# A change to a kernel

A Trainium2 kernel in raw Bass. Each change is traced through the code before it is run; then its result is given, and at the end why.

## The inputs

The reference program's inputs, by name, type and shape:

~~~text
x: float32 [4, 256, 256]
ctx_512: float32 [4, 256, 64]
L0_attn_W_DKV_w: float32 [64, 256]
L0_attn_W_DKV_b: float32 [64]
L0_attn_W_UK_w: float32 [2048, 64]
L0_attn_W_UK_b: float32 [2048]
L0_attn_W_UV_w: float32 [2048, 64]
L0_attn_W_UV_b: float32 [2048]
L0_attn_W_KR_w: float32 [64, 128]
L0_attn_W_KR_b: float32 [64]
L0_attn_W_DQ_w: float32 [192, 256]
L0_attn_W_DQ_b: float32 [192]
L0_attn_W_UQ_w: float32 [2048, 192]
L0_attn_W_UQ_b: float32 [2048]
L0_attn_W_QR_w: float32 [64, 128]
L0_attn_W_QR_b: float32 [64]
L0_attn_W_O_w: float32 [256, 2048]
L0_attn_W_O_b: float32 [256]
L0_xattn_W_k: float32 [64, 64]
L0_xattn_b_k: float32 [64]
L0_xattn_ln_gamma: float32 [256]
L0_xattn_ln_beta: float32 [256]
L0_ffn_w_router: float32 [256]
L0_ffn_wq: float32 [256, 2048]
L0_ffn_bq: float32 [2048]
L0_ffn_wk: float32 [256, 1024]
L0_ffn_bk: float32 [1024]
L0_ffn_wv: float32 [256, 1024]
L0_ffn_bv: float32 [1024]
L0_ffn_wo: float32 [2048, 256]
L0_ffn_w_gate: float32 [256, 1024]
L0_ffn_w_up: float32 [256, 1024]
L0_ffn_w_down: float32 [1024, 256]
L0_ffn_ln1_w: float32 [256]
L0_ffn_ln2_w: float32 [256]
L1_attn_w_qkv: float32 [768, 256]
L1_attn_b_qkv: float32 [768]
L1_attn_w_out: float32 [256, 256]
L1_attn_b_out: float32 [256]
L1_xattn_Wq: float32 [256, 256]
L1_xattn_Wkv_expand: float32 [512, 64]
L1_xattn_Wout: float32 [256, 256]
L1_ffn_gate_weight: float32 [28, 256]
L1_ffn_w_gate: float32 [28, 256, 176]
L1_ffn_w_up: float32 [28, 256, 176]
L1_ffn_w_down: float32 [28, 176, 256]
~~~

## The kernel

This version passes the check below. Parts that the changes do not touch are left out, as marked.

~~~python
import itertools
from collections import namedtuple
from contextlib import ExitStack
import numpy as np
import concourse.bass as bass
from concourse import mybir
F32 = mybir.dt.float32
BF16 = mybir.dt.bfloat16
F32R = mybir.dt.float32r
ALU = mybir.AluOpType
ACT = mybir.ActivationFunctionType
X = mybir.AxisListType.X
NEG = -1.0e30
NCH = 39
# ... lines 15 to 20 stand in the diff
Fill = namedtuple("Fill", "t full free k f")
class Chain:
    def __init__(self, sem):
        self.sem, self.n = sem, 0
    def mark(self, ins):
        ins.then_inc(self.sem, 1)
        self.n += 1
class Plan:
    def __init__(self):
        self.seq, self.fills = [], {}
        self.k, self.f = [0] * 8, [0] * 8
    def add(self, name, *args, banks=(), told=True):
        self.seq.append((name, args))
        mine = []
        for b in banks:
            mine.append((b, self.k[b], self.f[b]))
            self.k[b] += 1
# ... lines 38 to 44 stand in the diff
    p = Plan()
    add = p.add
# ... lines 47 to 68 left out
        for hf in range(2):
# ... lines 70 to 143 left out
    for hf in range(2):
# ... lines 145 to 157 left out
    def l1a_out(b):
        add("ao_t", b, banks=[1])
        yield
# ... lines 161 to 193 stand in the diff
                add("m1", t + 1, (2, 3))
# ... lines 195 to 211 stand in the diff
            yield
# ... lines 213 to 250 left out
    def l1x(bs, extra_):
        heads = [(b, h) for b in bs for h in range(16)]
        asked = []
        def extra():
            if extra_ and next(extra_[0], "end") == "end":
                extra_.pop(0)
        def ask():
            for b in bs:
                if b not in asked and b in x3:
                    asked.append(b)
                    extra_.append(x_pre(b))
        for i in range(len(heads) + 5):
            if i < len(heads):
                b = heads[i][0]
                while b not in preq:
                    ask()
                    extra()
                    yield
            if 2 <= i <= len(heads) + 1:
                b, h = heads[i - 2]
                add("xt", 16 * b + h, banks=[x_bank(b)[2]])
            if i >= 5:
                b, h = heads[i - 5]
                add("xpv", 16 * b + h, banks=[x_bank(b)[3]])
                if h == 15:
                    if b + 2 < 4:
                        extra_.append(x_kv(b + 2))
                    extra_.append(x_end(b))
                    extra_.append(router(b))
            if i < len(heads):
                b, h = heads[i]
                add("xs", 16 * b + h, banks=[x_bank(b)[(16 * b + h) % 2]])
                if i % 16 >= 4:
                    ask()
            yield
            if extra_:
                extra()
                yield
    def moe(hf):
        n0 = hf * NCH
        for c in range(NCH + LAG):
            if c < NCH:
                n = n0 + c
                if n + 1 < 2 * NCH:
# ... lines 295 to 301 stand in the diff
                if n == n0:
                    add("y0", hf, banks=[2, 3], told=False)
                add("dn", n)
                if n == n0 + NCH - 1:
                    add("out", hf)
            yield
    def drive(main, side, ratio):
        due = 0.0
        for _ in main:
            due += ratio
            while side is not None and due >= 1.0:
                due -= 1.0
                if next(side, "end") == "end":
                    side = None
        return side
    side = None
# ... lines 318 to 324 stand in the diff
        next(side)
# ... lines 326 to 343 stand in the diff
    return p
def program(nc, D):
    ctx = ExitStack()
    with ctx:
        P = plan()
        sems = {}
        def sem(name):
            if name not in sems:
                sems[name] = ctx.enter_context(nc.semaphore(name))
            return sems[name]
        def sb(name, shape, dt=F32):
            return ctx.enter_context(nc.sbuf_tensor(name, shape, dt))
        B = [ctx.enter_context(nc.psum_tensor(f"B{i}", [128, 512], F32)) for i in range(8)]
        full = [sem(f"bank{i}_full") for i in range(8)]
        free = [sem(f"bank{i}_free") for i in range(8)]
        def fills(name, *args):
            return [Fill(B[b], full[b], free[b], k, f) for b, k, f in P.fills[(name, *args)]]
        def fill(name, *args):
            return fills(name, *args)[0]
        x = sb("x", [128, 8, 256])
        xh = sb("xh", [128, 8, 256])
# ... lines 365 to 372 stand in the diff
        zb = sb("zb", [1, 512], BF16)
        st = sb("st", [128, 8, 6])
        mv = sb("mv", [128, 8, 2])
        rs = sb("rs", [128, 8])
        r1_base = (nc.sbuf_base + 31) // 32 * 32
        R1 = sb("R1", [128, 9248])
        r2_base = (nc.sbuf_base + 31) // 32 * 32
        R2 = sb("R2", [128, 13120])
        def view(R, off, *shape, parts=128):
            n = int(np.prod(shape))
            v = R[0:parts, off:off + n]
            if len(shape) == 2:
                v = v.rearrange("p (a b) -> p a b", b=shape[1])
            elif len(shape) == 3:
                v = v.rearrange("p (a b c) -> p a b c", b=shape[1], c=shape[2])
            return v
        class Carve:
            def __init__(self, R, size, at=0):
                self.R, self.size, self.at = R, size, at
            def __call__(self, *shape, parts=128):
                v = view(self.R, self.at, *shape, parts=parts)
                self.at += int(np.prod(shape))
                assert self.at <= self.size, self.at
                return v
        c1 = Carve(R1, 9248)
        wuq, wuk, wuv, wot = c1(16, 193), c1(16, 65), c1(16, 64), c1(16, 256)
# ... lines 399 to 411 stand in the diff
        bqkv = sb("bqkv", [128, 4096])
        fwo_base = (nc.sbuf_base + 31) // 32 * 32
        fwo = sb("fwo", [128, 16, 256])
        fgu_base = (nc.sbuf_base + 31) // 32 * 32
# ... lines 416 to 422 stand in the diff
        w1q = fg[:, 0:1536].rearrange("p (a b) -> p a b", a=2)
        b1q = fg[:, 1536:2304]
        w1o = fg[:, 2304:2816].rearrange("p (a b) -> p a b", a=2)
        b1o = fg[:, 2816:3072]
        xq = sb("xq", [128, 2, 4, 128])
        xk = sb("xk", [64, 4, 128])
# ... lines 429 to 435 stand in the diff
        cq0, cq1 = c2(1024), c2(1024, parts=65)
# ... lines 437 to 453 left out
        sx = c3(8, 6)
# ... lines 455 to 461 stand in the diff
            r = []
            for k in "hl":
                r.append(nc.alloc_sbuf_tensor_at(name + k, [128, *shape], F32R, offset=at))
# ... lines 465 to 485 left out
        PTf = rp[:, 0:16, :]
# ... lines 487 to 493 stand in the diff
        Sel = qkT[:, 0:8, :]
# ... lines 495 to 502 stand in the diff
        tmp = Pf.rearrange("p a b -> p (a b)")
        r1_at = r1_base
        def over_r1(name, *shape):
            nonlocal r1_at
            t = nc.alloc_sbuf_tensor_at(name, [128, *shape], F32R, offset=r1_at)
            r1_at += 4 * int(np.prod(shape))
            assert r1_at <= r1_base + 4 * 9248
# ... lines 510 to 517 stand in the diff
        ul_ = [over_r1(f"ul{i}", 512) for i in range(2)]
        dh_ = [over_r1(f"dh{i}", 256) for i in range(4)]
# ... lines 520 to 526 stand in the diff
        Sx = [sT(256) for _ in range(2)]
# ... lines 528 to 543 left out
        r30 = [c2(30) for _ in range(2)]
# ... lines 545 to 552 stand in the diff
        def pv4(buf, i, order):
            v = buf[:, i * 1024:(i + 1) * 1024]
            if order == "hgd":
                return v.rearrange("p (h g d) -> p h g d", g=16, d=16)
            return v.rearrange("p (g h d) -> p g h d", h=16, d=16)
        block = ctx.enter_context(nc.Block())
        @block.sync
        def _(e):
            def load(group, out, name):
                e.dma_start(out, D[name]).then_inc(sem("d_" + group), 16)
            load("i", ident[:, :], "ident")
            for b in range(4):
                e.dma_start(x[:, 2 * b:2 * b + 2, :], D["x"][:, 2 * b:2 * b + 2, :]).then_inc(sem(f"d_x{b}"), 16)
            load("s", wuq, "wuq")
            load("s", wuk, "wuk")
# ... lines 568 to 581 stand in the diff
            def ld_wqkv():
# ... lines 583 to 597 left out
            def ld_l1():
                u = fills("gu", 1)[1]
                e.wait_ge(u.full, u.f + 1)
                for name, dst in (("w1q", w1q), ("b1q", b1q), ("w1o", w1o), ("b1o", b1o), ("xv", xv), ("xo", xo)):
                    load("m", dst, name)
# ... lines 603 to 609 stand in the diff
                if half == 0:
                    return
                b, c = divmod(t, 2)
# ... lines 613 to 616 left out
                if c == 1:
                    src = D["scr"][b].rearrange("(q h) (m l) d -> (h m) q (l d)", q=2, l=16)
# ... lines 619 to 621 left out
# ... lines 622 to 627 stand in the diff
                    fetch(n + NR)
            def out(hf):
                for q in range(2):
                    t0 = 4 * hf + 2 * q
                    u = fills("y0", hf)[q]
# ... lines 633 to 639 stand in the diff
            e.wait_ge(sem("d_out"), 64)
        @block.tensor
        def _(e):
            def mm(out, l, r, start, stop):
                return e.matmul(out, l, r, start=start, stop=stop, skip_group_check=True)
# ... lines 645 to 648 left out
            def tr(out, a, idt=None):
                return e.transpose(out, a, ident[:, :] if idt is None else idt)
            def room(u):
                if u.k:
                    e.wait_ge(u.free, u.k)
# ... lines 654 to 662 left out
            def lat_mm(hf, i):
# ... lines 664 to 666 left out
                if i == 0:
                    if hf == 0:
                        e.wait_ge(sem("d_c"), 64)
# ... lines 670 to 723 left out
            def kvT_(hf):
                u = fill("kvT", hf)
# ... lines 726 to 737 stand in the diff
# ... lines 738 to 838 left out
            def pick():
                u0, u1, u2 = fills("pick")
                for c in range(2):
                    a = mm(u0.t[0:4, c * 128:c * 128 + 128], scf[:, 5 * c:5 * c + 34:11], ident[:, :], True, True)
                a.then_inc(u0.full, 1)
                e.wait_ge(sem("mask"), 1)
                for c in range(2):
# ... lines 846 to 853 stand in the diff
                for t in range(8):
                    e.wait_ge(sem("sel"), t + 1)
                    a = mm(u3.t[:, 0:256], Sel[:, t, :], xh[:, t, :], t == 0, t == 7)
# ... lines 857 to 973 left out
            def a_mm(t):
# ... lines 975 to 988 left out
            def sums(t, half):
# ... lines 990 to 1003 stand in the diff
# ... lines 1004 to 1028 left out
            def pair_tr(u, b, name):
                room(u)
                for i in range(2):
# ... lines 1032 to 1038 stand in the diff
            def xp_q(b, g):
# ... lines 1040 to 1108 left out
            def rt_g(b):
# ... lines 1110 to 1115 left out
                        a = mm(u.t[:, s * 32:s * 32 + 28], xT[:, k, t * 128:t * 128 + 128], gt[:, k, :], k == 0, k == 1)
# ... lines 1117 to 1127 stand in the diff
                s = n % 2
                u = fill("up0", n)
                if c == 0:
                    e.wait_ge(sem("xTl"), 2 * hf + 2)
                e.wait_ge(sem("ul"), n + 1)
                room(u)
                for k in range(2):
                    js = slice(2 * k * 128, 2 * k * 128 + 128)
                    a = three(u.t[:, :], (uh_[s][:, js], ul_[s][:, js]), (xTh[hf][:, k, :], xTl[hf][:, k, :]), k == 0, k == 1)
                a.then_inc(u.full, 1)
# ... lines 1138 to 1156 stand in the diff
                    mm(u.t[:, :], zb[0:1, 0:128], zb[0:1, :], True, False)
# ... lines 1158 to 1180 left out
        def _(e):
# ... lines 1182 to 1192 left out
            def ln_stat(tiles):
                for t in tiles:
# ... lines 1195 to 1204 stand in the diff
# ... lines 1205 to 1208 left out
            def lat_mm(hf, i):
                u = fill("lat_mm", hf, i)
                cs_ = slice(hf * 512, hf * 512 + 512)
                if i == 0:
                    e.wait_ge(sem("cks_hi"), hf + 1)
                    e.scalar_tensor_tensor(out=cks[1][:, cs_], in0=u.t[:, :], scalar=cols[:, 0:1], in1=cks[0][:, cs_],
                                           op0=ALU.add, op1=ALU.subtract).then_inc(u.free, 1)
# ... lines 1216 to 1221 left out
            def lat_ckn(hf):
# ... lines 1223 to 1229 stand in the diff
                n = (128, 65)[c]
                src = u.t[0:n, 0:260].rearrange("p (h c) -> p h c", h=4)
                dst = [m[0:n, 2 * g:2 * g + 2, :].rearrange("p a (h c) -> p (a h) c", h=2) for m in (M0, M1)[c]]
                e.wait_ge(sem("M_hi"), 2 * g + c + 1)
                e.tensor_tensor(dst[1], src[:, :, 0:64], dst[0], ALU.subtract).then_inc(u.free, 1)
            def Uw(p):
                u = fill("U", p)
                e.wait_ge(sem("U_hi"), p + 1)
                e.tensor_tensor(U[1][:, p, :], u.t[:, 0:256], U[0][:, p, :], ALU.subtract).then_inc(u.free, 1)
# ... lines 1239 to 1346 left out
            def x0_sc(b):
                for ic in range(2):
# ... lines 1349 to 1352 left out
                    elif ic == 0:
# ... lines 1354 to 1360 stand in the diff
            def rest(k):
                e.drain().then_inc(sem("rest"), 1)
                e.wait_ge(sem("rest"), 4 * (k + 1))
# ... lines 1364 to 1380 stand in the diff
                e.wait_ge(u2.full, u2.f + 1)
                for b in range(4):
                    a = e.scalar_tensor_tensor(out=cT[:, :, b], in0=u2.t[:, b:8:4], scalar=float(32 * b), in1=mT[:, :, b],
                                               op0=ALU.add, op1=ALU.mult)
                    if b < 3:
                        own.mark(a)
# ... lines 1387 to 1393 stand in the diff
                e.wait_ge(u3.full, u3.f + 1)
                e.tensor_copy(xs, u3.t[:, 0:256]).then_inc(u3.free, 1)
            def rms(k):
                u = fill(f"rms{k}")
                src, col, ln_col = ((xs, 3, 3), (xs1, 4, 5))[k - 1]
                e.wait_ge(sem("sq"), k)
# ... lines 1400 to 1402 left out
                e.tensor_scalar(xn, src, sm[:, col:col + 1], None, ALU.mult).then_inc(sem("xn"), 1)
# ... lines 1404 to 1408 left out
            def rms1():
# ... lines 1410 to 1412 left out
                e.tensor_reduce(sm[:, 0:1], u5.t[:, 0:4], X, ALU.add).then_inc(u5.free, 1)
# ... lines 1414 to 1422 left out
            def rot(i, h0):
# ... lines 1424 to 1427 left out
                src = qkv[:, h0 * 128:(h0 + 4) * 128].rearrange("p (h d) -> p h d", d=128)
# ... lines 1429 to 1508 left out
                    e.wait_ge(sem("m2g"), 2 * t - 2)
                    e.wait_ge(sem("m2v"), 2 * t - 2)
# ... lines 1511 to 1523 left out
            def r1(t, i):
                if i % 2:
                    e.wait_ge(own.sem, at_["m1", t, i])
# ... lines 1527 to 1529 left out
                e.tensor_reduce(Sv, pv4(pr, i, "hgd"), X, ALU.add).then_inc(sem("r1"), 1)
            def sm1(t):
                s = t % 2
                Sv = Sx[s].rearrange("p (h g) -> p h g", g=16)
                e.wait_ge(sem("r1"), 4 * t + 4)
                own.mark(e.tensor_reduce(ms[s], Sv, X, ALU.max))
                again()
                e.tensor_tensor(Sv, Sv, ms[s].rearrange("p (h o) -> p h o", o=1).to_broadcast([128, 16, 16]),
                                ALU.subtract).then_inc(sem("a_s"), 1)
            def sm2(t):
# ... lines 1540 to 1546 left out
                e.tensor_tensor(Sv, Sv, ms[s].rearrange("p (h o) -> p h o", o=1).to_broadcast([128, 16, 16]),
                                ALU.mult).then_inc(sem("a_p"), 1)
            def m2(t, i, j):
# ... lines 1550 to 1558 stand in the diff
                e.wait_ge(u.full, u.f + 1)
# ... lines 1560 to 1564 left out
            def xp_stat(b):
# ... lines 1566 to 1572 stand in the diff
                e.wait_ge(u.full, u.f + 1)
# ... lines 1574 to 1579 left out
                e.tensor_scalar(mxx[m][:, 2:4], mxx[m][:, 0:2], -SX, None, ALU.mult).then_inc(sem("x_nm"), 1)
# ... lines 1581 to 1593 left out
            def xe_t(b, qc):
                u = fill("xe_t", b, qc)
                src = u.t[:, :].rearrange("p (h d) -> p h d", d=32)
# ... lines 1597 to 1602 left out
                e.tensor_tensor(Ox[:, qc, :].rearrange("p (h d) -> p h d", d=16), src[:, :, 0:16],
                                rcx[:, qc, :].rearrange("p (h o) -> p h o", o=1).to_broadcast([128, 16, 16]),
                                ALU.mult).then_inc(u.free, 1)
# ... lines 1606 to 1610 left out
            def rt_stat(b):
                u = fill("xe_m", b)
# ... lines 1613 to 1619 stand in the diff
                for s in range(2):
                    e.tensor_reduce(rr[s][:, 0:1], u.t[:, s * 32:s * 32 + 28], X, ALU.max, negate=True).then_inc(sem("rt_m"), 1)
            def rt_k(b):
                u = fill("rt_g", b)
                got = [None, None]
                def step(s, ins):
                    own.mark(ins)
                    got[s] = own.n
                def after(s):
                    e.wait_ge(own.sem, got[s])
# ... lines 1630 to 1648 left out
                for s in range(2):
                    after(s)
                    step(s, e.tensor_scalar(rr[s][:, 3:4], rr[s][:, 3:4], 1e-20, None, ALU.add))
                for s in range(2):
# ... lines 1653 to 1680 stand in the diff
                    e.wait_ge(sem("th"), n + 1)
# ... lines 1682 to 1688 stand in the diff
                if n < NCH:
                    a = e.scalar_tensor_tensor(out=th, in0=th, scalar=0.5, in1=u.t[:, :], op0=ALU.mult, op1=ALU.mult)
# ... lines 1691 to 1699 stand in the diff
                for q in range(2):
                    t0 = 4 * hf + 2 * q
# ... lines 1702 to 1716 left out
        def _(e):
            own = Chain(sem("act"))
            def copy(out, a):
# ... lines 1720 to 1729 stand in the diff
# ... lines 1730 to 1732 left out
            def lat_mm(hf, i):
# ... lines 1734 to 1736 left out
                src, col = u.t[0:rows, :], cols[0:rows, i:i + 1]
                e.wait_ge(u.full, u.f + 1)
                if i == 0:
                    e.activation(cks[0][:, cs_], src, ACT.Identity, bias=col).then_inc(sem("cks_hi"), 1)
                else:
                    e.activation((cq0, cq1)[i - 1][0:rows, cs_], src, ACT.Identity, bias=col).then_inc(u.free, 1)
            def M(g, c):
                u = fill("M", g, c)
                n = (128, 65)[c]
                src = u.t[0:n, 0:260].rearrange("p (h c) -> p h c", h=4)
# ... lines 1747 to 1749 left out
                copy(dst, src[:, :, 0:64]).then_inc(sem("M_hi"), 1)
# ... lines 1751 to 1806 left out
            def x0_exp(b):
                for ic in range(2):
                    t = 2 * b + ic
                    e.wait_ge(sem("x0_max"), t + 1)
                    e.activation(eX[ic], z[ic], ACT.Exp, bias=rx[:, t, 2:3], scale=1.0,
                                 accum_out=rx[:, t, 3:4]).then_inc(sem("x0_exp"), 1)
# ... lines 1813 to 1815 left out
            def gather():
                u4 = fills("gather")[1]
                e.wait_ge(u4.full, u4.f + 1)
                copy(cs[:, 0:128], u4.t[:, 0:128]).then_inc(u4.free, 1)
# ... lines 1820 to 1826 stand in the diff
                e.wait_ge(u5.free, u5.k + 1)
                e.activation(sm[:, 1:2], sm[:, 0:1], ACT.Tanh, scale=0.5).then_inc(sem("gate_t"), 1)
# ... lines 1829 to 1837 left out
            def fS(g):
# ... lines 1839 to 1844 left out
                for hh in range(4):
                    h = 4 * g + hh
                    a = e.activation(Pf[:, h, :], sv[:, hh, :], ACT.Exp, bias=mxf[:, 1, h:h + 1], scale=SF,
                                     accum_out=mxf[:, 2, h:h + 1])
# ... lines 1849 to 1872 left out
                    e.wait_ge(sem("sums"), 4 * t + 4)
# ... lines 1874 to 1939 left out
            def rt_tr(b):
                hf, c0 = divmod(b, 2)
                u = fill("rt_tr", b)
                src = u.t[:, :].rearrange("p (c n) -> p c n", c=2)
                e.wait_ge(u.full, u.f + 1)
                copy(xT[:, :, b * 256:b * 256 + 256], src).then_inc(sem("rt_x"), 1)
                copy(xTh[hf][:, :, c0 * 256:c0 * 256 + 256], src).then_inc(u.free, 1)
                e.wait_ge(u.free, u.k + 1)
                e.sem_inc(sem("rt_x"), 1)
            def rt_g(b):
# ... lines 1950 to 1953 left out
                for s in range(2):
                    a = e.activation(p30[s][:, 0:28], u.t[:, s * 32:s * 32 + 28], ACT.Exp, bias=rr[s][:, 0:1], scale=1.0,
                                     accum_out=rr[s][:, 1:2])
                a.then_inc(u.free, 1)
            def split(n):
# ... lines 1959 to 1965 stand in the diff
                    e.wait_ge(w.full, w.f + 1)
                else:
# ... lines 1968 to 1972 left out
            def up0(n):
                u, th = fill("up0", n), thb[n % 2]
# ... lines 1975 to 1977 left out
                if n < NCH:
                    e.activation(th, u.t[:, :], ACT.Tanh, scale=0.5).then_inc(sem("th"), 1)
# ... lines 1980 to 1987 stand in the diff
# ... lines 1988 to 1997 left out
        def _(e):
# ... lines 1999 to 2062 left out
            def l1_init():
# ... lines 2064 to 2074 left out
            def m1(t, ii):
# ... lines 2076 to 2081 left out
                if t:
                    e.wait_ge(sem("r1"), 4 * t - 1 + i // 2)
                e.tensor_tensor(pv4(pr, i, "hgd"), q3[:, 4 * i:4 * i + 4].to_broadcast(SH), k3, ALU.mult).then_inc(sem("m1g"), 1)
            def m2(t, i, j):
# ... lines 2086 to 2094 stand in the diff
                e.wait_ge(sem("rt_x"), 2 * b + 2)
                e.tensor_tensor(xTl[hf][:, :, hs], xT[:, :, b * 256:b * 256 + 256], xTh[hf][:, :, hs],
                                ALU.subtract).then_inc(sem("xTl"), 1)
            def split(n):
                s, r, d = n % 2, ring[n % NR], n % 4
                e.wait_ge(sem("uh"), n + 1)
                e.tensor_tensor(ul_[s][:, :], r[:, 0:512], uh_[s][:, :], ALU.subtract).then_inc(sem("ul"), 1)
                e.wait_ge(sem("dh"), n + 1)
                e.tensor_tensor(dl_[d][:, :], r[:, 512:768], dh_[d][:, :], ALU.subtract).then_inc(sem("dl"), 1)
            def up1(n):
                m = n % 3
                e.wait_ge(sem("hh"), n + 1)
                e.tensor_tensor(hl_[m][:, :], thb[n % 2], hh_[m][:, :], ALU.subtract).then_inc(sem("hl"), 1)
# ... lines 2108 to 2117 left out
def lay(inp):
# ... lines 2119 to 2151 left out
    bf = mybir.dt.np(BF16)
# ... lines 2153 to 2171 left out
    d["xq"] = pad(i["L1_xattn_Wq"].T).reshape(2, 128, 4, 128).transpose(1, 0, 2, 3)
    d["xk"] = pad(i["L1_xattn_Wkv_expand"][0:256].T)
# ... lines 2174 to 2183 stand in the diff
        full = np.zeros((NCH * 128, 2, 128), f)
        full[0:4928] = a
        full = full.reshape(NCH, 128, 2, 128).transpose(0, 3, 2, 1)
        w.reshape(NCH, 128, 6, 128)[:, :, u, :] = full[:, :, 0]
        w.reshape(NCH, 128, 6, 128)[:, :, 2 + u, :] = full[:, :, 1]
    w[0:4928, 512:768] = i["L1_ffn_w_down"].reshape(4928, 256)
    d["wmo"] = w.reshape(NCH, 128, 768)
# ... lines 2191 to 2196 stand in the diff
    from concourse.bass_utils import run_bass_kernel_spmd as _run
    nc = _bacc.Bacc("TRN2", target_bir_lowering=False, num_devices=1)
    arrays, D = {}, {}
    for name, a in lay(inputs).items():
        arrays[f"in_{name}"] = a
        D[name] = nc.dram_tensor(f"in_{name}", a.shape, mybir.dt.from_np(a.dtype), kind="ExternalInput").ap()
# ... lines 2203 to 2207 left out
~~~

## The check

Each version is built for the chip and then run in the instruction-level simulator with its race detector on. The run must end, and the outputs must be finite and agree with the reference within bounds. A version can fail by a data race, a semaphore race, a deadlock, NaN or inf, wrong values, a read of memory that it has not written, or a refusal by the build. The simulator fills memory that was never written with NaN and refuses most reads of bytes that still belong to an earlier tile.

## Change 1, to the kernel above

~~~diff
--- before.py
+++ after.py
@@ -15,6 +15,7 @@
 NP = 32
 NR = 2
 LAG = 2
+RATIO = 1.45
 SA = float(128) ** -0.5
 SF = float(128) ** -0.5
 SX = 0.25
@@ -38,7 +39,11 @@
             self.f[b] += told
         self.fills[(name, *args)] = mine
 def x_bank(b):
-    return (2, 3, 4, 5, 6) if b < 3 else (0, 0, 1, 7, 1)
+    return (2, 3, 4, 5, 6) if b < 2 else (6, 7, 0, 1, 1)
+def segments(c):
+    r0, r1 = c * 128, min(c * 128 + 128, 28 * 176)
+    cuts = [r0] + [r for r in range(0, r1, 176) if r > r0] + [r1]
+    return [(a - r0, z - r0, a // 176) for a, z in zip(cuts, cuts[1:])]
 def late_bank(b):
     return 6 if b < 2 else 1
 def plan():
@@ -161,33 +166,33 @@
         add("ao_m", b, banks=[1])
         x3.add(b)
         yield
-    def l1a():
-        add("a_mm", 0, banks=[1, 7])
-        add("a_add", 0)
-        yield
-        add("m1", 0, (0, 1))
-        add("m1", 0, (2, 3))
-        yield
-        for t in range(8):
-            nx = t + 1 < 8
+    def l1a(t0, t1):
+        add("a_mm", t0, banks=[1, 7])
+        add("a_add", t0)
+        yield
+        add("m1", t0, (0, 1))
+        add("m1", t0, (2, 3))
+        yield
+        for t in range(t0, t1):
+            nx = t + 1 < t1
             add("r1", t, 1)
             if nx:
                 add("a_mm", t + 1, banks=[1, 7])
             yield
             add("r1", t, 3)
-            if t:
-                add("sum", t - 1, 0, banks=[0], told=False)
+            if t > t0:
+                add("m2", t - 1, 3, 2)
             yield
-            if nx:
-                add("a_add", t + 1)
             add("r1", t, 0)
+            if t > t0:
+                add("sum", t - 1, 1)
             yield
             add("r1", t, 2)
             yield
             add("sm1", t)
+            if nx:
+                add("a_add", t + 1)
             yield
-            if t:
-                add("sum", t - 1, 1)
             if nx:
                 add("m1", t + 1, (0, 1))
                 yield
@@ -195,17 +200,17 @@
                 yield
             add("sm2", t)
             yield
-            for i, j in ((1, 0), (3, 2)):
-                add("m2", t, i, j)
-                yield
-            if t % 2 == 0 and t:
+            add("m2", t, 1, 0)
+            add("sum", t, 0, banks=[0], told=False)
+            yield
+            if t % 2 == 0 and t > t0:
                 yield from l1a_out(t // 2 - 1)
-        add("sum", 7, 0, banks=[0], told=False)
-        yield
-        add("sum", 7, 1)
+        add("m2", t1 - 1, 3, 2)
+        yield
+        add("sum", t1 - 1, 1)
         for _ in range(5):
             yield
-        yield from l1a_out(3)
+        yield from l1a_out(t1 // 2 - 1)
     def x_kv(b):
         for g in range(3):
             add("x_kv", b, g, banks=[6])
@@ -295,7 +300,7 @@
                     add("split", n + 1)
                 add("up0", n, banks=[4])
                 yield
-                add("up1", n, banks=[5, 6])
+                add("up1", n, banks=[5])
                 yield
             if c >= LAG:
                 n = n0 + c - LAG
@@ -318,7 +323,7 @@
     for t in range(8):
         add("l1_tr", t, banks=[2 + t % 4])
         if t == 1:
-            side = l1a()
+            side = l1a(0, 4)
             next(side)
     kv = [x_kv(0), x_kv(1)]
     while 0 not in x3:
@@ -326,18 +331,20 @@
         if kv and next(kv[0], "end") == "end":
             kv.pop(0)
     extra_ = []
-    side = drive(l1x((0, 1, 2), extra_), side, 0.95)
+    side = drive(l1x((0, 1), extra_), side, 0.95)
     for _ in side or ():
         pass
     while 1 not in cwc:
         if next(extra_[0], "end") == "end":
             extra_.pop(0)
+    add("cw0")
     add("split", 0)
     def second():
-        yield from l1x((3,), extra_)
+        yield from l1a(4, 8)
+        yield from l1x((2, 3), extra_)
         while extra_:
             yield from extra_.pop(0)
-    side = drive(moe(0), second(), 0.5)
+    side = drive(moe(0), second(), RATIO)
     for _ in side or ():
         pass
     drive(moe(1), None, 0)
@@ -365,8 +372,6 @@
         xT = sb("xT", [128, 2, 1024])
         ctxT = sb("ctxT", [65, 1024])
         ident = sb("ident", [128, 128])
-        utri = sb("utri", [128, 128])
-        iota1 = sb("iota1", [128, 128])
         identb = sb("identb", [128, 128], BF16)
         negm = sb("negm", [128, 4, 128], BF16)
         ones = sb("ones", [128, 128])
@@ -399,13 +404,12 @@
         wqkv = view(R1, 0, 2, 4096)
         buv = sb("buv", [128, 16])[:, :]
         bo = sb("bo", [1, 256])[:, :]
-        wdkv = sb("wdkv", [128, 2, 128])
-        wdq = sb("wdq", [128, 2, 192])
+        r3 = Carve(sb("R3", [128, 2436]), 2436)
+        wdkv, wdq, rope, nT = r3(2, 128), r3(2, 192), r3(2, 128), r3(2, 128)
+        wrb, junk, utri, iota1 = r3(256), r3(256), r3(128), r3(128)
+        cs, bkvb, wk1, wk4 = r3(132), r3(64), r3(64, parts=65), r3(256, parts=4)
         cols = sb("cols", [128, 8])
-        bkvb = sb("bkvb", [128, 64])
-        wk1 = sb("wk1", [65, 64])
         gb = sb("gb", [128, 2, 256])
-        wrb = sb("wrb", [128, 256])
         mh = sb("mh", [128, 1])
         early = sb("early", [128, 1])
         bqkv_base = (nc.sbuf_base + 31) // 32 * 32
@@ -416,7 +420,6 @@
         fgu = sb("fgu", [128, 2, 2048])
         fwd_base = (nc.sbuf_base + 31) // 32 * 32
         fwd = sb("fwd", [128, 8, 256])
-        rope = sb("rope", [128, 2, 128])
         fg = fgu[:, :, :].rearrange("p a b -> p (a b)")
         fwo_ = fwo[:, :, :].rearrange("p a b -> p (a b)")
         fwd_ = fwd[:, :, :].rearrange("p a b -> p (a b)")
@@ -429,7 +432,6 @@
         xv = fg[0:64, 3584:3840]
         xo = fg[:, 3072:3584].rearrange("p (a b) -> p a b", a=2)
         gt = sb("gt", [128, 2, 28])
-        selm = bqkv[0:84, 0:NCH * 64].bitcast(BF16)
         SelT = sb("SelT", [128, 8, 128])
         c2 = Carve(R2, 13120)
         T0, T1 = c2(16), c2(16, parts=65)
@@ -455,7 +457,6 @@
         mvx = c3(8, 2)
         rx = c3(8, 4)
         scz = sb("scz", [128, 8, 5])
-        junk = sb("junk", [128, 256])
         at = bqkv_base
         def parts(name, *shape):
             nonlocal at
@@ -487,7 +488,6 @@
         oT = view(R2, 0, 16, 128)
         hT = Pf[:, 0:8, :]
         r2c = Carve(R1, 9248, 8192)
-        wk4 = sb("wk4", [4, 256])
         m8 = sb("m8", [4, 8])
         mT = sb("mT", [128, 2, 4])
         cT = sb("cT", [128, 2, 4])
@@ -495,8 +495,6 @@
         xs = r2c(256)
         xs1 = r2c(256)
         xn = r2c(256)
-        cs = sb("cs", [128, 132])
-        nT = sb("nT", [128, 2, 128])
         sm = sb("sm", [128, 8])
         mxf = sb("mxf", [128, 3, 16])
         scf = scz[:, :, :].rearrange("p a b -> p (a b)")
@@ -510,8 +508,8 @@
             return t
         xTh = [over_r1("xTh", 2, 512)]
         xTl = [over_r1("xTl", 2, 512)]
-        xTh.append(nc.alloc_sbuf_tensor_at("xTh1", [128, 2, 512], F32R, offset=fwo_base))
-        xTl.append(nc.alloc_sbuf_tensor_at("xTl1", [128, 2, 512], F32R, offset=fwo_base + 4096))
+        xTh.append(nc.alloc_sbuf_tensor_at("xTh1", [128, 2, 512], F32R, offset=bqkv_base))
+        xTl.append(nc.alloc_sbuf_tensor_at("xTl1", [128, 2, 512], F32R, offset=bqkv_base + 4096))
         hh_ = [over_r1(f"hh{i}", 512) for i in range(3)]
         hl_ = [over_r1(f"hl{i}", 512) for i in range(3)]
         uh_ = [over_r1(f"uh{i}", 512) for i in range(2)]
@@ -520,7 +518,7 @@
         dl_ = [over_r1(f"dl{i}", 256) for i in range(4)]
         c2 = Carve(R2, 13120)
         pr = fwo_
-        pr2 = view(R1, 2048, 4096)
+        pr2 = r3.R[:, 0:2048]
         bq = Carve(bqkv, 4096, 2496)
         q1 = [bq(768) for _ in range(2)]
         sT = Carve(SelT[:, :, :].rearrange("p a b -> p (a b)"), 1024)
@@ -545,8 +543,12 @@
         m8b = [c2(8) for _ in range(2)]
         rr = [c2(4) for _ in range(2)]
         cwr = [c2(28) for _ in range(2)]
-        cwp = [sb(f"cwp{i}", [128, 3, 28], BF16) for i in range(2)]
-        cwT = [fg[0:84, 3840:4096].bitcast(BF16), fwo_[0:84, 2048:2304].bitcast(BF16)]
+        cwT = fg[0:28, 3840:4096]
+        cwb = [xh[:, 4 + 2 * i:6 + 2 * i, :].rearrange("p a b -> p (a b)") for i in range(2)]
+        cw_n, cw_all = {}, [0, 0]
+        for n in range(2 * NCH):
+            cw_all[n % 2] += len(segments(n % NCH))
+            cw_n[n] = cw_all[n % 2]
         ring = [c2(768) for _ in range(NR)]
         thb = [gb[:, :, :].rearrange("p a b -> p (a b)"), sb("thb", [128, 512])[:, :]]
         SH = [128, 4, 16, 16]
@@ -568,14 +570,14 @@
             load("s2", wuv, "wuv")
             load("s2", wot, "wot")
             load("k", ctxT[:, :], "ctxT")
-            load("k", wk1[:, :], "wk1")
+            load("k", wk1, "wk1")
             load("k", gb[:, :, :], "gb")
-            load("k", wrb[:, :], "wrb")
-            load("k", utri[:, :], "utri")
-            load("k", iota1[:, :], "iota1")
+            load("k", wrb, "wrb")
+            load("k", utri, "utri")
+            load("k", iota1, "iota1")
             load("kb", identb[:, :], "identb")
             load("kb", negm[:, :, :], "negm")
-            load("f", rope[:, :, :], "rope")
+            load("f", rope, "rope")
             load("l", xq[:, :, :, :], "xq")
             load("l", xk[:, :, :], "xk")
             load("l", gt[:, :, :], "gt")
@@ -603,7 +605,6 @@
             def fetch(n):
                 e.dma_start(ring[n % NR], D["wmo"][n % NCH, :, :]).then_inc(sem(f"ring{n % NR}"), 16)
             def l1_init():
-                load("lb", selm, "selm")
                 for n in range(NR):
                     fetch(n)
             def sums(t, half):
@@ -622,6 +623,27 @@
                     e.wait_ge(sem(f"scrw{t - 1}"), 16)
                     e.wait_ge(sem(f"scrw{t}"), 16)
                     e.dma_start(zin[b % 2], src).then_inc(sem(f"scrr{b}"), 16)
+            def rt_c(b):
+                u = fill("rt_c", b)
+                e.wait_ge(u.free, u.k + 1)
+                e.dma_start(D["cwd"][:, b * 256:b * 256 + 256], cwT).then_inc(sem(f"cwd{b}"), 16)
+            def weights(n):
+                hf, c = divmod(n, NCH)
+                for r0, r1, ex in segments(c):
+                    src = D["cwd"][ex:ex + 1, hf * 512:hf * 512 + 512].to_broadcast([r1 - r0, 512])
+                    e.dma_start(cwb[n % 2][r0:r1, :], src).then_inc(sem(f"cwb{n % 2}"), 16)
+            def cw0():
+                e.wait_ge(sem("cwd0"), 16)
+                e.wait_ge(sem("cwd1"), 16)
+                weights(0)
+                weights(1)
+            def up1(n):
+                if n + 2 < 2 * NCH:
+                    if n + 2 == NCH:
+                        e.wait_ge(sem("cwd2"), 16)
+                        e.wait_ge(sem("cwd3"), 16)
+                    e.wait_ge(sem("hw"), n + 1)
+                    weights(n + 2)
             def split(n):
                 if n + NR < 2 * NCH:
                     e.wait_ge(sem("dl"), n + 1)
@@ -633,7 +655,8 @@
                     e.wait_ge(u.free, u.k + 1)
                     e.dma_start(D["outv"][:, t0:t0 + 2, :], x[:, t0:t0 + 2, :]).then_inc(sem("d_out"), 16)
             mine = {"ld_wqkv": ld_wqkv, "ld_bqkv": ld_bqkv, "ld_fgu": ld_fgu, "rest": rest, "ld_l1": ld_l1,
-                    "l1_init": l1_init, "sum": sums, "split": split, "out": out}
+                    "l1_init": l1_init, "sum": sums, "rt_c": rt_c, "cw0": cw0, "up1": up1, "split": split,
+                    "out": out}
             for name, args in P.seq:
                 if name in mine:
                     mine[name](*args)
@@ -726,12 +749,12 @@
                 if hf == 0:
                     e.wait_ge(sem("d_k"), 96)
                 room(u)
-                mm(u.t[0:64, :], wk1[:, :], ctxT[:, hf * 512:hf * 512 + 512], True, True).then_inc(u.full, 1)
+                mm(u.t[0:64, :], wk1, ctxT[:, hf * 512:hf * 512 + 512], True, True).then_inc(u.full, 1)
             def kvn_():
                 u = fill("kvn")
                 room(u)
                 for t in range(8):
-                    a = mm(u.t[:, t * 64:(t + 1) * 64], ctxT[:, t * 128:(t + 1) * 128], wk1[:, :], True, True)
+                    a = mm(u.t[:, t * 64:(t + 1) * 64], ctxT[:, t * 128:(t + 1) * 128], wk1, True, True)
                 a.then_inc(u.full, 1)
             def QV(k):
                 u, j = fill("QV", k), k + 2
@@ -846,8 +869,8 @@
                     a = tr(u1.t[:, c * 4:c * 4 + 4], wk4[:, c * 128:c * 128 + 128], ident[0:4, 0:4])
                 a.then_inc(u1.full, 1)
                 e.wait_ge(u1.free, u1.k + 1)
-                mm(u2.t[:, 0:4], utri[:, :], mT[:, 0, :], True, True)
-                mm(u2.t[:, 4:8], utri[:, :], mT[:, 1, :], True, False)
+                mm(u2.t[:, 0:4], utri, mT[:, 0, :], True, True)
+                mm(u2.t[:, 4:8], utri, mT[:, 1, :], True, False)
                 mm(u2.t[:, 4:8], ones[:, :], mT[:, 0, :], False, True).then_inc(u2.full, 1)
             def gather():
                 u3, u4, u5, u6, u7 = fills("gather")
@@ -990,14 +1013,14 @@
                 u = fill("sum", t, 0)
                 if half == 0:
                     room(u)
-                for i in ((1, 3), (0, 2))[half]:
+                for i in ((1, 0), (3, 2))[half]:
                     if i % 2:
                         e.wait_ge(sem("m2v"), 2 * t + 1 + i // 2)
                     else:
                         e.wait_ge(sem("m2g"), 2 * t + 1 + i // 2)
                     for g in range(4):
-                        a = mm(u.t[:, 0:256], ident[:, :], pr2[:, i * 1024 + g * 256:i * 1024 + g * 256 + 256],
-                               i == 1 and g == 0, i == 2 and g == 3)
+                        o = i % 2 * 1024 + g * 256
+                        a = mm(u.t[:, 0:256], ident[:, :], pr2[:, o:o + 256], i == 1 and g == 0, i == 2 and g == 3)
                     a.then_inc(sem("sums"), 1)
             def ao_t(b):
                 u = fill("ao_t", b)
@@ -1032,7 +1055,7 @@
                     t = 2 * b + i
                     e.wait_ge(sem(name), t + 1)
                     for c in range(2):
-                        a = tr(u.t[:, (2 * c + i) * 128:(2 * c + i) * 128 + 128], xh[:, t, c * 128:(c + 1) * 128])
+                        a = tr(u.t[:, (2 * c + i) * 128:(2 * c + i) * 128 + 128], xh[:, t % 4, c * 128:(c + 1) * 128])
                 a.then_inc(u.full, 1)
             def xp_tr(b):
                 pair_tr(fill("xp_tr", b), b, "xh_x")
@@ -1117,11 +1140,10 @@
                 a.then_inc(u.full, 1)
             def rt_c(b):
                 u = fill("rt_c", b)
-                pb = u.t[:, :].bitcast(BF16)
                 room(u)
                 for s in range(2):
-                    e.wait_ge(sem("cwp"), 2 * b + s + 1)
-                    a = tr(pb[0:84, s * 128:s * 128 + 128], cwp[s][:, :, :].rearrange("p a b -> p (a b)"), identb[:, :])
+                    e.wait_ge(sem("cwr"), 2 * b + s + 1)
+                    a = tr(u.t[0:28, s * 128:s * 128 + 128], cwr[s])
                 a.then_inc(u.full, 1)
             def up0(n):
                 hf, c = divmod(n, NCH)
@@ -1138,19 +1160,12 @@
             def up1(n):
                 hf, c = divmod(n, NCH)
                 s = n % 2
-                u, v = fills("up1", n)
+                u = fill("up1", n)
                 room(u)
                 for k in range(2):
                     js = slice((2 * k + 1) * 128, (2 * k + 1) * 128 + 128)
                     a = three(u.t[:, :], (uh_[s][:, js], ul_[s][:, js]), (xTh[hf][:, k, :], xTl[hf][:, k, :]), k == 0, k == 1)
                 a.then_inc(u.full, 1)
-                if c == 0:
-                    w = fill("rt_c", 2 * hf + 1)
-                    e.wait_ge(w.free, w.k + 1)
-                    if hf == 0:
-                        e.wait_ge(sem("d_lb"), 16)
-                room(v)
-                mm(v.t[:, :], selm[:, c * 128:c * 128 + 128], cwT[hf], True, True).then_inc(v.full, 1)
             def y0(hf):
                 for u in fills("y0", hf):
                     room(u)
@@ -1195,10 +1210,10 @@
                     stat(t, x[:, t, :], st[:, t, :], mv[:, t, :], rs[:, t:t + 1],
                          lambda v, t=t: e.tensor_scalar(v, mv[:, t, 1:2], 1e-5, None, ALU.add))
                     at_[t] = lns.n
-            def ln_xh(tiles, name):
+            def ln_xh(tiles, name, slots=8):
                 for t in tiles:
                     e.wait_ge(sem("rstd"), at_[t])
-                    e.tensor_scalar(xh[:, t, :], x[:, t, :], mv[:, t, 0:1], rs[:, t:t + 1], ALU.subtract,
+                    e.tensor_scalar(xh[:, t % slots, :], x[:, t, :], mv[:, t, 0:1], rs[:, t:t + 1], ALU.subtract,
                                     ALU.mult).then_inc(sem(name), 1)
             def lat_stat(hf):
                 e.wait_ge(sem(f"d_x{2 * hf}"), 16)
@@ -1223,7 +1238,7 @@
                 u = fill("lat_ckn", hf)
                 e.wait_ge(u.full, u.f + 1)
                 e.tensor_tensor(ckn[:, 4 * hf:4 * hf + 4, 0:64], u.t[:, 0:256].rearrange("p (t c) -> p t c", c=64),
-                                bkvb[:, :].rearrange("p (o c) -> p o c", o=1).to_broadcast([128, 4, 64]),
+                                bkvb.rearrange("p (o c) -> p o c", o=1).to_broadcast([128, 4, 64]),
                                 ALU.add).then_inc(u.free, 1)
             def M(g, c):
                 u = fill("M", g, c)
@@ -1354,7 +1369,7 @@
                         e.wait_ge(own.sem, at_["sc"])
                     else:
                         again()
-                    own.mark(e.tensor_tensor_reduce(junk[:, :], xh[:, t, :], wrb[:, :], 1.0, 0.0, ALU.mult, ALU.add,
+                    own.mark(e.tensor_tensor_reduce(junk, xh[:, t, :], wrb, 1.0, 0.0, ALU.mult, ALU.add,
                                                     scz[:, t, t // 2:t // 2 + 1]))
                     at_["sc"] = own.n
                     e.tensor_tensor(x[:, t, :], x[:, t, :], xh[:, t, :], ALU.add)
@@ -1364,17 +1379,17 @@
             def pick():
                 u0, u1, u2 = fills("pick")
                 e.wait_ge(u0.full, u0.f + 1)
-                a = e.tensor_copy(wk4[:, :], u0.t[0:4, 0:256])
+                a = e.tensor_copy(wk4, u0.t[0:4, 0:256])
                 a.then_inc(u0.free, 1)
                 e.wait_ge(u0.free, u0.k + 1)
                 for r in range(4):
                     if r:
                         again()
-                    own.mark(e.max(m8[:, :], wk4[:, :]))
+                    own.mark(e.max(m8[:, :], wk4))
                     again()
-                    own.mark(e.match_replace(wk4[:, :], m8[:, :], wk4[:, :], -3.0e38))
+                    own.mark(e.match_replace(wk4, m8[:, :], wk4, -3.0e38))
                 again()
-                e.tensor_scalar(wk4[:, :], wk4[:, :], -3.0e38, None, ALU.is_equal).then_inc(sem("mask"), 1)
+                e.tensor_scalar(wk4, wk4, -3.0e38, None, ALU.is_equal).then_inc(sem("mask"), 1)
                 e.wait_ge(u1.full, u1.f + 1)
                 e.tensor_copy(mT[:, :, :], u1.t[:, 0:8].rearrange("p (c b) -> p c b", c=2)).then_inc(u1.free, 1)
                 e.wait_ge(u1.free, u1.k + 1)
@@ -1387,7 +1402,7 @@
                 a.then_inc(u2.free, 1)
                 e.wait_ge(u2.free, u2.k + 1)
                 for t in range(8):
-                    e.tensor_scalar(Sel[:, t, :], iota1[:, :], cT[:, t % 2, t // 2:t // 2 + 1], None,
+                    e.tensor_scalar(Sel[:, t, :], iota1, cT[:, t % 2, t // 2:t // 2 + 1], None,
                                     ALU.is_equal).then_inc(sem("sel"), 1)
             def gather():
                 u3 = fills("gather")[0]
@@ -1550,9 +1565,9 @@
                 Pg = Sx[t % 2].rearrange("p (h g o) -> p g h o", g=16, o=1)[:, 4 * i:4 * i + 4].to_broadcast(SH)
                 vg = q1[t % 2][:, 512 + 64 * i:576 + 64 * i].rearrange("p (g o d) -> p g o d", o=1, d=16).to_broadcast(SH)
                 e.wait_ge(sem("a_p"), t + 1)
-                if t:
-                    e.wait_ge(sem("sums"), 4 * t - 3 + i // 2)
-                e.tensor_tensor(pv4(pr2, i, "ghd"), Pg, vg, ALU.mult).then_inc(sem("m2v"), 1)
+                if t or i == 3:
+                    e.wait_ge(sem("sums"), 4 * t - 1 if i == 1 else 4 * t + 1)
+                e.tensor_tensor(pv4(pr2, 1, "ghd"), Pg, vg, ALU.mult).then_inc(sem("m2v"), 1)
             def ao_m(b):
                 u = fill("ao_m", b)
                 xv_ = x[:, 2 * b:2 * b + 2, :]
@@ -1566,7 +1581,7 @@
                 e.wait_ge(own.sem, at_["x3", b])
                 ln_stat((2 * b, 2 * b + 1))
             def xp_xh(b):
-                ln_xh((2 * b, 2 * b + 1), "xh_x")
+                ln_xh((2 * b, 2 * b + 1), "xh_x", 4)
             def x_s(i):
                 u = fill("xs", i)
                 m = i % 4
@@ -1613,7 +1628,7 @@
                 e.wait_ge(u.free, u.k + 1)
                 ln_stat((2 * b, 2 * b + 1))
             def rt_xh(b):
-                ln_xh((2 * b, 2 * b + 1), "xh_rt")
+                ln_xh((2 * b, 2 * b + 1), "xh_rt", 4)
             def rt_g(b):
                 u = fill("rt_g", b)
                 e.wait_ge(u.full, u.f + 1)
@@ -1653,28 +1668,17 @@
                     after(s)
                     step(s, e.reciprocal(rr[s][:, 3:4], rr[s][:, 3:4]))
                 for s in range(2):
+                    if s == 0 and b:
+                        w = fill("rt_c", b - 1)
+                        e.wait_ge(w.full, w.f + 1)
                     after(s)
-                    step(s, e.tensor_scalar(cwr[s], r30[s][:, 0:28], rr[s][:, 3:4], None, ALU.mult))
-                for k in range(3):
-                    for s in range(2):
-                        if k == 0 and s == 0 and b:
-                            w = fill("rt_c", b - 1)
-                            e.wait_ge(w.full, w.f + 1)
-                        after(s)
-                        a = e.tensor_copy(cwp[s][:, k, :], cwr[s])
-                        if k == 2:
-                            a.then_inc(sem("cwp"), 1)
-                        else:
-                            step(s, a)
-                    if k < 2:
-                        for s in range(2):
-                            after(s)
-                            step(s, e.tensor_tensor(cwr[s], cwr[s], cwp[s][:, k, :], ALU.subtract))
+                    e.tensor_scalar(cwr[s], r30[s][:, 0:28], rr[s][:, 3:4], None, ALU.mult).then_inc(sem("cwr"), 1)
             def rt_c(b):
                 u = fill("rt_c", b)
-                hf, c0 = divmod(b, 2)
-                e.wait_ge(u.full, u.f + 1)
-                e.tensor_copy(cwT[hf][:, c0 * 256:c0 * 256 + 256], u.t[:, :].bitcast(BF16)[0:84, 0:256]).then_inc(u.free, 1)
+                e.wait_ge(u.full, u.f + 1)
+                if b:
+                    e.wait_ge(sem(f"cwd{b - 1}"), 16)
+                e.tensor_copy(cwT, u.t[0:28, 0:256]).then_inc(u.free, 1)
             def up0(n):
                 if n < NCH:
                     u, th = fill("up0", n), thb[n % 2]
@@ -1682,7 +1686,7 @@
                     e.scalar_tensor_tensor(out=th, in0=th, scalar=1.0, in1=u.t[:, :], op0=ALU.add,
                                            op1=ALU.mult).then_inc(u.free, 1)
             def up1(n):
-                u, v = fills("up1", n)
+                u = fill("up1", n)
                 th, g = thb[n % 2], fill("up0", n)
                 e.wait_ge(u.full, u.f + 1)
                 e.wait_ge(g.free, g.k + 1)
@@ -1691,9 +1695,9 @@
                 else:
                     a = e.tensor_tensor(th, u.t[:, :], th, ALU.mult)
                 a.then_inc(u.free, 1)
-                e.wait_ge(v.full, v.f + 1)
+                e.wait_ge(sem(f"cwb{n % 2}"), 16 * cw_n[n])
                 e.wait_ge(u.free, u.k + 1)
-                e.tensor_tensor(th, v.t[:, :], th, ALU.mult).then_inc(v.free, 1)
+                e.tensor_tensor(th, cwb[n % 2], th, ALU.mult).then_inc(sem("hw"), 1)
             def out(hf):
                 us = fills("y0", hf)
                 e.wait_ge(sem("dn"), NCH * (hf + 1))
@@ -1720,10 +1724,10 @@
                 return e.activation(out, a, ACT.Copy)
             e.wait_ge(sem("const"), 1)
             e.activation(early[:, :], mh[:, :], ACT.Exp)
-            e.dma_start(wdkv[:, :, :], D["wdkv"]).then_inc(sem("d_c"), 16)
-            e.dma_start(wdq[:, :, :], D["wdq"]).then_inc(sem("d_c"), 16)
+            e.dma_start(wdkv, D["wdkv"]).then_inc(sem("d_c"), 16)
+            e.dma_start(wdq, D["wdq"]).then_inc(sem("d_c"), 16)
             e.dma_start(cols[:, :], D["cols"]).then_inc(sem("d_c"), 16)
-            e.dma_start(bkvb[:, :], D["bkvb"]).then_inc(sem("d_c"), 16)
+            e.dma_start(bkvb, D["bkvb"]).then_inc(sem("d_c"), 16)
             e.dma_start(buv, D["buv"]).then_inc(sem("d_s2"), 16)
             e.dma_start(bo, D["bo"]).then_inc(sem("d_s2"), 16)
             def lat_tr(t):
@@ -1820,7 +1824,7 @@
             def rms(k):
                 w = (fills("gather")[0], fill("fW"))[k - 1]
                 e.wait_ge(w.free, w.k + 1)
-                e.activation(junk[:, :], (xs, xs1)[k - 1], ACT.Square, accum_out=sm[:, 2 + k:3 + k]).then_inc(sem("sq"), 1)
+                e.activation(junk, (xs, xs1)[k - 1], ACT.Square, accum_out=sm[:, 2 + k:3 + k]).then_inc(sem("sq"), 1)
             def rms1():
                 rms(1)
                 u5 = fills("gather")[2]
@@ -1959,7 +1963,7 @@
                 s, r, d = n % 2, ring[n % NR], n % 4
                 e.wait_ge(sem(f"ring{n % NR}"), 16 * (n // NR + 1))
                 if n >= 2:
-                    w = fills("up1", n - 2)[0]
+                    w = fill("up1", n - 2)
                 else:
                     w = fill("sum", 7, 0)
                 if n >= 2:
@@ -1980,8 +1984,8 @@
                 else:
                     e.activation(th, u.t[:, :], ACT.Silu).then_inc(u.free, 1)
             def up1(n):
-                v, m = fills("up1", n)[1], n % 3
-                e.wait_ge(v.free, v.k + 1)
+                m = n % 3
+                e.wait_ge(sem("hw"), n + 1)
                 if n >= 3:
                     e.wait_ge(sem("dn"), n - 2)
                 copy(hh_[m][:, :], thb[n % 2]).then_inc(sem("hh"), 1)
@@ -2086,9 +2090,9 @@
                 Pg = Sx[t % 2].rearrange("p (h g o) -> p g h o", g=16, o=1)[:, 4 * j:4 * j + 4].to_broadcast(SH)
                 vg = q1[t % 2][:, 512 + 64 * j:576 + 64 * j].rearrange("p (g o d) -> p g o d", o=1, d=16).to_broadcast(SH)
                 e.wait_ge(sem("a_p"), t + 1)
-                if t:
-                    e.wait_ge(sem("sums"), 4 * t - 1 + j // 2)
-                e.tensor_tensor(pv4(pr2, j, "ghd"), Pg, vg, ALU.mult).then_inc(sem("m2g"), 1)
+                if t or j == 2:
+                    e.wait_ge(sem("sums"), 4 * t if j == 0 else 4 * t + 2)
+                e.tensor_tensor(pv4(pr2, 0, "ghd"), Pg, vg, ALU.mult).then_inc(sem("m2g"), 1)
             def rt_tr(b):
                 hf, c0 = divmod(b, 2)
                 hs = slice(c0 * 256, c0 * 256 + 256)
@@ -2174,10 +2178,6 @@
     d["xv"] = i["L1_xattn_Wkv_expand"][256:512].T
     d["xo"] = kc(i["L1_xattn_Wout"].T)
     d["gt"] = kc(i["L1_ffn_gate_weight"].T)
-    e = np.zeros((3, 28, NCH * 128), f)
-    for k in range(28):
-        e[:, k, k * 176:(k + 1) * 176] = 1.0
-    d["selm"] = e.reshape(84, NCH * 128).astype(bf)
     w = np.zeros((NCH * 128, 768), f)
     for u, nm in enumerate(("L1_ffn_w_gate", "L1_ffn_w_up")):
         a = i[nm].transpose(0, 2, 1).reshape(4928, 2, 128)
@@ -2191,6 +2191,7 @@
     return {k: np.ascontiguousarray(v) for k, v in d.items()}
 def extra(nc, D, o):
     D["scr"] = nc.dram_tensor("scr", (4, 16, 256, 16), F32).ap()
+    D["cwd"] = nc.dram_tensor("cwd", (28, 1024), F32).ap()
     D["outv"] = o.rearrange("b (c p) n -> p (b c) n", p=128)
 def kernel(**inputs):
     import concourse.bacc as _bacc
~~~

### Trace

1. Hunks in order:
- Constants: `RATIO = 1.45`; `x_bank` gives banks 2–6 for b<2 and 6, 7, 0, 1, 1 otherwise; `segments` is new.
- Plan `l1a(t0, t1)`: the m2/sum order changes; `a_mm` stays on banks 1, 7 and sum on bank 0.
- Plan `moe`: `up1` keeps only bank 5.
- Plan tail: `l1a(0, 4)`, `l1x((0, 1))`, `cw0`, `split 0`, then `moe(0)` beside `l1a(4, 8)` and `l1x((2, 3))`.
- Buffers: twelve small tensors go into `R3` (2436 words); `selm` and `cwp` are gone; `xTh[1]`/`xTl[1]` move to `bqkv_base`; `pr2` becomes `r3.R[:, 0:2048]`; `cwT` is a [28, 256] view; `cwb` lies in `xh` slots 4–7.
- Sync: loads take views; `rt_c`, `cw0`, `up1` and `weights` are new, with semaphores `cwd{b}`, `cwb0/1`, `hw`.
- PE: `sums` reads in order 1, 0, 3, 2 from two slots; `pair_tr` reads `xh[:, t % 4]`; `rt_c` is an F32 transpose; the selm matmul is gone.
- DVE: `ln_xh` gets `slots`; the `cwp` chain is gone; `rt_c`, `up1` and `m2` waits change.
- ACT: view operands; in `split`, `w = fill("up1", n - 2)`; `up1` waits on `hw`.
- GpSimd: `m2` waits change. Host: `selm` is dropped and DRAM `cwd` [28, 1024] added.

2. R3 size: 256+384+256+256 = 1152; +256+256+128+128 = 1920; +132+64+64+256 = 2436. The assert `self.at <= self.size` holds, and the words equal those removed elsewhere. `pr2` covers words 0–2047, so it overlaps everything through `iota1` and the first 128 columns of `cs`. Their printed uses (rope, nT, wrb, junk, utri, iota1, cs) are layer-0 work that feeds the `x` from which layer 1's inputs are computed. No conflict appears in printed lines; the intermediate chain is left out.

3. Are the two-slot `pr2` counts right? PE raises `sums` for i = 1, 0, 3, 2 to 4t+1, 4t+2, 4t+3, 4t+4. DVE writes slot 1: i=1 waits 4t-1, the previous tile's i=3; i=3 waits 4t+1, this tile's i=1. At t=4: 15 and 17. GpSimd slot 0: j=0 waits 4t (previous j=2) and j=2 waits 4t+2. At t=0, i=3 waits 1 and j=2 waits 2. PE's start flag falls on i=1, g=0 and its stop on i=2, g=3, the first and last issued. Each value matches its producer.

4. Plan order for one tile: `m2(t,1,0)`, `sum(t,0)`, later `m2(t,3,2)`, `sum(t,1)`. For t=0 with t1=4, `m2(0,3,2)` is placed at t=1 after `r1(1,3)`, followed by `sum(0,1)`; `sm1(1)` comes later. The last tile of each call gets both after the loop. Here the order is consistent across engines.

5. Routing weights: `segments(0)` gives rows 0–128 of expert 0. `segments(1)` has r0=128, r1=256, cut at 176: (0,48,0), (48,128,1). `segments(38)` has r0=4864, r1=4928: (0,64,27). Rows 64–127 of `cwb[0]` then keep chunk 36's values, finite, and the padded weight rows are zero. DVE waits `16 * cw_n[n]`, the full running total for that parity. `weights(n + 2)` is issued only after `hw` reaches n+1, when chunk n's DVE read has finished and its own loads had already been waited for. Two chunks' DMAs therefore never mix on one `cwb` semaphore; within a chunk only the full total is waited for, as completion by 16 per DMA requires.

6. `cwT` reuse: DVE `rt_c(b)` waits `cwd{b-1}` at 16 before overwriting. Sync waits `u.free` at `u.k + 1` before storing. `cwr` reuse waits on the PE transpose of b-1. In `xh`, `cwb` holds slots 4–7 while `ln_xh(..., 4)` writes slots 0–3, and `pair_tr` uses the same modulus. This is closed by `xh[:, t % slots, :]` and `xh[:, t % 4, ...]`.

7. `xTh[1]` takes words 0–1023 of `bqkv` and `xTl[1]` words 1024–2047; `q1` starts at 2496. They are disjoint, so `pr` in `fwo` stays free for tiles 4–7.

8. Removed blocks: PE's wait on `w.free` of `rt_c` and on `d_lb` guarded the selm matmul, which is gone. On sync, `cw0` waits `cwd0`/`cwd1`, and before chunk 39 `up1` waits `cwd2`/`cwd3`. That replaces them.

9. The interleaving has changed, so every wait naming a late tile needs a test. ACT's `split(n)` has `if n >= 2: w = fill("up1", n - 2)`, `else: w = fill("sum", 7, 0)`. Then for n>=2 it waits `w.full`, and an `else:` follows whose body is left out. Question: can tile 7's sum finish before ACT's `split(0)`? The plan has `add("cw0")`, `add("split", 0)`, and only then `second()`, whose first part is `yield from l1a(4, 8)`. Formerly `l1a()` ran all eight tiles and was drained by `for _ in side or (): pass` before `split 0`.

10. Who completes `sum 7`? ACT itself takes part: the printed ACT line `e.wait_ge(sem("sums"), 4 * t + 4)` is its share of the sum step, for t=4..7 placed after `split 0` in the plan. `sum(7,0)` is the last of eight sum fills on bank 0. At `split(0)` the fills for tiles 4, 5, 6 and 7 are still to come, each with a `room(u)` wait on PE for the prior free. Whichever of bank 0's counters the hidden body takes from `w`, its value for tile 7 lies beyond tile 3's.

11. Could the others advance without ACT? After `r1`, DVE issues `sm1(4)`, whose subtraction raises `a_s`; `sm2(4)` raises `a_p` to 5 and needs the exponentials between them. The ACT exponential lines for `l1a` are left out, but DVE's printed lines contain none and ScalarE is the engine for them. Both m2 halves wait `a_p` at t+1, hence `sums` stops at 16. ACT is in strict order, as the Trainium skill says of ScalarE queues in its TensorE page, so it cannot pass a blocked `split(0)` to reach tile 4. ACT waits for tile 7, and tile 7 waits for ACT. No ratio changes this, since `split 0` precedes the whole side generator.

12. Does the old guard still have a purpose that might exempt it? `pr2` left R1, so tile 7 no longer touches `uh_`/`dh_`, yet the `else` assignment is kept verbatim and nothing in the diff alters its wait. The first lost progress is at chunk 0: `uh` never reaches 1, GpSimd's `split(0)` waits there, and PE `up0(0)` waits on `ul`.

13. Weighing: counts, space and the DMA weight path close on printed lines. The circular wait between ACT's `split(0)` and tile 7's sum is certain on every schedule if the hidden `else` body waits on the `w` it was given, which is its evident role. No earlier race was found. The forecast is a hang.

Verdict before the run: it deadlocks (chance of passing: 5 in 100).

### Result

The version deadlocked.

~~~text
DeadlockException: Deadlock detected!
simulate(): machine quiescent with 13 timeline(s) still parked — deadlock:
  Core 0: ACT waits for an instruction of its own.
  Core 0: ACT is stuck at I-10439 (Activation, kernel.py:1724): bank0_free (Sem108) is 34 and must be >= 38. ACT I-10478 (Activation, kernel.py:1724) would add 1, but comes 25 instructions after this wait, on the same engine; 35 more instructions would add to it.
  Core 0: PE is stuck at I-3353 (EventSemaphore, just before kernel.py:667): ul (Sem180) is 0 and must be >= 1. PL I-11931 (TensorTensor, kernel.py:2105) would add 1, but PL is stuck at it; 77 more instructions would add to it.
  Core 0: SP is stuck at I-158 (DMACopy, kernel.py:606): dl (Sem146) is 0 and mu
~~~

## Trying a fix

Steps 9 to 11 found this: ACT `split(0)` waits at `bank0_free` 34 for 38, tile 7's release. Tiles 4 to 7 supply those four increments later on ACT. PE's `ul` and SP's `dl` follow; the message is cut there. The guard must name tile 3, last before `split(0)`.

~~~diff
--- before.py
+++ after.py
@@ -1966,5 +1966,5 @@
                     w = fill("up1", n - 2)
                 else:
-                    w = fill("sum", 7, 0)
+                    w = fill("sum", 3, 0)
                 if n >= 2:
                     e.wait_ge(w.full, w.f + 1)
~~~

Bank 0's count for tile 3 is 38 - 4 = 34, already reached. `pr2` now lies in R3, so later tiles write none of `uh_` or `dh_`, while layer-0 readers of R1 precede tile 3's sum. The main risk is order: SP waits `cwd2` and `cwd3` at `up1(37)`, and `RATIO` must place both stores earlier. Left-out waits and banks 0 and 1, shared by the late heads, could hide another fault. Chance of passing: 77 in 100.

The patched version passed the check.

The pass confirms that tile 3's release breaks the cycle and that the `cwd2`/`cwd3` waits at `up1(37)` can be met; the patched version was not run on a chip. The patch cures the fault and gives up no part of the change. "The guard must name tile 3" is too strong: tile 2's release would break the cycle too. That layer-0 readers of `R1` precede tile 3's sum rests partly on left-out lines.

## Why change 1 failed

The rule is that an engine working in order cannot wait for a release that it makes later itself. The ScalarE queue is strict FIFO by the Trainium skill's TensorE page. Before the change, all eight tiles were placed before `split 0`, so the wait for tile 7 could be met. The old `pr2` covered words 2048 to 6143 of `R1`, and `uh_` lies at 5120 to 6143. By code and queue rule a chip would hang too; not run.

The trace in hindsight. The forecast was right, and by the right cause. Steps 9 to 11 decided it.

Recounted: `R3` is 2436 words, and the `m2` waits on DVE at t=4 are 15 and 17. Three details are false. Step 10 says that either bank-0 counter's value for tile 7 lies beyond tile 3's; that holds for `k` alone, because the sum fills are added with `told=False` and `self.f[b] += told` then leaves `f` unchanged. Step 11 lets DVE reach `sm1(4)`, but `drive` places `up0(0)` before the first step of `l1a(4, 8)`, and PE is parked there on `ul`, so `a_mm(4)` is never issued and tile 4 does not start. Step 12 says that tile 7 no longer touches `dh_`, but it never did: `dh_` starts at word 7168 of `R1`, past the old `pr2`. None of them changes the forecast.

Steps 9, 10 and 13 rested on the left-out `else` body, and step 11 on left-out exponential lines. The message settles the first: the wait is on `bank0_free`. The pass of the patched version settles step 2's open doubt about `pr2` over `R3` only as far as the simulator goes.

To carry over. When a change splits a phase and moves part of it behind another one in the issue plan, check each earlier-placed wait that names an item of the moved part: the releases that the waiting engine makes itself must come before the wait in its own order, and those of other engines must not depend on work that it does after the wait.
